# A change to a kernel

A Trainium2 kernel in Tile. Each change is traced through the code before it is run; then its result is given, and at the end why.

## The inputs

From the reference program:

~~~python
kernel_name = 'mk_xattn_ffn_d2_seqx_r8_8b9961'
~~~

The reference program's inputs, by name, type and shape:

~~~text
x: float32 [32, 64, 512]
ctx_4096: float32 [32, 64, 512]
mask_1x1xSxS2_ff0: float32 [1, 1, 64, 64]
L0_xattn_Wq_w: float32 [512, 512]
L0_xattn_Wq_b: float32 [512]
L0_xattn_Wk_w: float32 [512, 512]
L0_xattn_Wk_b: float32 [512]
L0_xattn_fn_w: float32 [512]
L0_xattn_qn_w: float32 [512]
L0_xattn_kn_w: float32 [512]
L0_ffn_c1_w: float32 [16, 512]
L0_ffn_c2_w: float32 [1792, 16]
L0_ffn_w1: float32 [1792, 512]
L0_ffn_w2t: float32 [1792, 512]
L1_xattn_Wq: float32 [4096, 512]
L1_xattn_Wk: float32 [1024, 512]
L1_xattn_Wv: float32 [1024, 512]
L1_xattn_Wo: float32 [512, 4096]
L1_xattn_q_norm_w: float32 [128]
L1_xattn_k_norm_w: float32 [128]
L1_ffn_weight: float32 [512, 512]
L1_ffn_bias: float32 [512]
L1_ffn_centroids: float32 [64, 512]
L1_ffn_assignments: int32 [512]
~~~

## The kernel

This version passes the check below. Parts that the changes do not touch are left out, as marked.

~~~python
from contextlib import ExitStack, contextmanager
import concourse.bass as bass
import concourse.tile as tile
from concourse import mybir
from concourse.masks import make_identity
from concourse._compat import with_exitstack
F32 = mybir.dt.float32
I32 = mybir.dt.int32
AF = mybir.ActivationFunctionType
ALU = mybir.AluOpType
AX = mybir.AxisListType
PSUM = bass.MemoryType.PSUM
P = 128
B = 32
S = 64
D = 512
C = D // P
NT = B * S // P
INTER = 1792
QW = 448
BLK = 32
NBQ = QW // BLK
HC = INTER // 2 // P
RANK = 16
G = 8
J = 4
HD = 128
NCL = 64
# ... lines 29 to 54 left out
):
    nc = tc.nc
    const = ctx.enter_context(tc.tile_pool(name="const", bufs=1))
    small = ctx.enter_context(tc.tile_pool(name="small", bufs=4))
    xpool = ctx.enter_context(tc.tile_pool(name="xpool", bufs=1))
    ident = const.tile([P, P], F32, name="ident")
    make_identity(nc, ident)
    ones = const.tile([P, 1], F32, name="ones")
    nc.vector.memset(ones, 1.0)
    eps5 = const.tile([P, 1], F32, name="eps5")
    nc.vector.memset(eps5, 1e-5)
    eps6 = const.tile([P, 1], F32, name="eps6")
    nc.vector.memset(eps6, 1e-6)
    down = const.tile([P, BLK], F32, name="down")
    nc.gpsimd.iota(
        down, pattern=[[-1, BLK]], base=BLK, channel_multiplier=0,
        allow_small_or_imprecise_dtypes=True,
    )
    XG = [xpool.tile([P, 4, D], F32, name=f"x_{i}", tag=f"x_{i}") for i in range(4)]
    X = [XG[t // 4][:, t % 4, :] for t in range(NT)]
    dram = ctx.enter_context(tc.tile_pool(name="dram", bufs=1, space=bass.MemoryType.DRAM))
    def ln_stats(mv, t):
        st = small.tile([P, 6], F32, name="st", tag="st")
        nc.vector.bn_stats(st, X[t])
        nc.vector.bn_aggr(mv, st)
    def ln_apply(xn, t, mean, rstd):
        nc.vector.tensor_scalar(xn, X[t], mean, rstd, ALU.subtract, ALU.mult)
    def layernorm(xn, t):
        mv = small.tile([P, 2], F32, name="mv", tag="mv")
        ln_stats(mv, t)
        rs = small.tile([P, 1], F32, name="rs", tag="rs")
        nc.scalar.activation(rs, mv[:, 1:2], AF.Sqrt, bias=eps5)
        nc.vector.reciprocal(rs, rs)
        ln_apply(xn, t, mv[:, 0:1], rs)
    def four_sums(eng, s, w11, w12, w21, w22, right, steps=(0, 1, 2, 3)):
        if right:
            pairs = ((w12, w11), (w22, s[0]), (w22, w12), (w21, s[1]))
        else:
            pairs = ((w21, w22), (s[0], w11), (w11, w21), (w12, s[1]))
        for k in steps:
            op = ALU.add if k == 0 and not right else ALU.subtract
            ins = eng.tensor_tensor(s[k], *pairs[k], op)
        return ins.ins
    ORDER = (1, 5, 6, 2, 7, 3, 4)
    UNUSED = {False: 2, True: 1}
    LEFT = {1: 0, 2: 1, 3: 7, 4: 3, 5: 4, 6: 5, 7: 6}
    RIGHT = {1: 0, 2: 2, 3: 3, 4: 7, 5: 4, 6: 5, 7: 6}
    def winograd(bank, mm, keep, put):
        b1 = bank()
        mm(1, b1, True)
        e1 = keep(0, b1)
        b2 = bank()
        mm(5, b2, True)
        e5 = keep(1, b2)
        mm(6, b1, False)
        u2 = keep(2, b1)
        b3 = bank()
        mm(2, b3, True)
        put(0, 0, b3, e1)
        mm(7, b1, False)
        put(1, 1, b1, e5)
        mm(3, b2, False)
        put(0, 1, b2, u2)
        mm(4, b1, False)
        put(1, 0, b1, None)
    def q_quarter(g, k):
        return wq1[g][:, 2 * (k % 2) : 2 * (k % 2) + 2, 256 * (k // 2) : 256 * (k // 2) + 256]
    def kv_quarter(p, k):
        return wkv1[2 * p + k % 2][:, 2 * (k // 2) : 2 * (k // 2) + 2, :]
    def o_quarter(g, k):
        return wo1[g][:, 2 * (k // 2) : 2 * (k // 2) + 2, 256 * (k % 2) : 256 * (k % 2) + 256]
    def kept(name, n):
        return [
            [dram.tile([P, 2, 256], F32, name=f"{name}_{g}_{k}", tag=f"{name}_{g}_{k}") for k in range(4)]
            for g in range(n)
        ]
    WQS, WKS, WOS = kept("wqs", G), kept("wks", G // 2), kept("wos", G)
    def transposed(ps, src):
        for c in range(C):
            nc.tensor.transpose(ps[:, c, :], src[:, c * P : (c + 1) * P], ident)
    with ExitStack() as l0:
        w1pool = l0.enter_context(tc.tile_pool(name="ffnw1", bufs=1, side="right"))
        C1R = w1pool.tile([P, C, 4, 32], F32, name="C1R")
        C2R = w1pool.tile([P, QW], F32, name="C2R")
        nc.vector.memset(C1R, 0.0)
        def place(n):
            return w1pool.tile([P, 2, QW], F32, name=n, tag=n)
        W1 = [[place(f"w1_{u}_{k}") for k in range(4)] for u in range(2)]
        for u in range(2):
            s = [place(f"w1s_{u}_{k}") for k in range(3)]
            W1[u] += [s[0], s[1], W1[u][UNUSED[True]], s[2]]
        prepool = l0.enter_context(tc.tile_pool(name="ffnprep", bufs=2, reuse_waits="tile"))
        W2S = [dram.tile([P, HC, 256], F32, name=f"w2s_{k}", tag=f"w2s_{k}") for k in range(4)]
        def prep(p, ps_t):
            xT = prepool.tile([P, C, 2 * P], F32, name=f"xT2_{p}", tag="xT2")
            for m in range(2):
                xn = prepool.tile([P, D], F32, name="xn2", tag="xn2")
                layernorm(xn, 2 * p + m)
                pt = ps_t.tile([P, C, P], F32, name="pt2", tag="pt")
                transposed(pt, xn)
                nc.scalar.copy(xT[:, :, m * P : (m + 1) * P], pt)
            pz = ps_t.tile([P, 2 * P], F32, name="pz", tag="pt")
            for c in range(C):
                nc.tensor.matmul(
                    pz, C1R[:, c].rearrange("p q r -> p (q r)"), xT[:, c, :],
                    start=c == 0, stop=c == C - 1,
                )
            z = prepool.tile([P, 2 * P], F32, name="z", tag="z", bufs=1)
            nc.scalar.copy(z, pz)
            return xT, z
        def sums(xT):
            q = [xT[:, 2 * k : 2 * k + 2, m * P : (m + 1) * P] for m in range(2) for k in range(2)]
            s = [prepool.tile([P, 2, P], F32, name=f"xs{k}", tag=f"xs{k}") for k in range(3)]
            q += [s[0], s[1], q[UNUSED[False]], s[2]]
            four_sums(nc.gpsimd, q[4:], *q[:4], False)
            return q
        with ExitStack() as pa:
            wpool = pa.enter_context(tc.tile_pool(name="l0w", bufs=1))
            wk = pa.enter_context(tc.tile_pool(name="l0work", bufs=2))
            ps_t = pa.enter_context(tc.tile_pool(name="ps_t", bufs=3, space=PSUM))
            ps_m = pa.enter_context(tc.tile_pool(name="ps_m", bufs=3, space=PSUM))
            ps_s = pa.enter_context(tc.tile_pool(name="ps_s", bufs=2, space=PSUM))
            WQ = wpool.tile([P, C, D], F32, name="WQ")
            WK = wpool.tile([P, C, D], F32, name="WK")
            bq = wpool.tile([P, D], F32, name="bq")
            bk = wpool.tile([P, D], F32, name="bk")
            fnb = wpool.tile([P, D], F32, name="fnb")
            colt = const.tile([P, 14], F32, name="colt")
            wqk = wpool.tile([P, C], F32, name="wqk")
            bmask = wpool.tile([P, P], F32, name="bmask")
# ... lines 185 to 187 left out
            def rows_of(i, ap):
                return ap[2 * i * P : (2 * i + 2) * P, :].rearrange("(a p) d -> p a d", p=P)
            def load_tokens(i):
                nc.sync.dma_start(XG[i // 2][:, 2 * (i % 2) : 2 * (i % 2) + 2, :], rows_of(i, x))
            def load_context(i):
                cn = wk.tile([P, 2, D], F32, name=f"cn_{i}", tag="cn", bufs=4)
                nc.sync.dma_start(cn, rows_of(i, cnat))
                return cn
            def load_turned(i):
                ct = wk.tile([P, C, 2 * P], F32, name=f"ct_{i}", tag="ct", bufs=2)
                nc.sync.dma_start(ct, cT[i // 2][:, :, 2 * P * (i % 2) : 2 * P * (i % 2 + 1)])
                return ct
            def norm_tokens(i, rs):
                mv = small.tile([P, 2, 2], F32, name="mv2", tag="mv2")
                for tt in range(2):
                    ln_stats(mv[:, tt, :], 2 * i + tt)
                nc.scalar.activation(rs, mv[:, :, 1], AF.Sqrt, bias=eps5)
                nc.vector.reciprocal(rs, rs)
                xn = wk.tile([P, 2, D], F32, name="xn", tag="xn")
                for tt in range(2):
                    ln_apply(xn[:, tt, :], 2 * i + tt, mv[:, tt, 0:1], rs[:, tt : tt + 1])
                return xn
            def norm_context(cn, rs):
                ss = small.tile([P, 2], F32, name="ss", tag="ss")
                for tt in range(2):
                    scr = wk.tile([P, D], F32, name="scr", tag="scr", bufs=1)
                    nc.scalar.activation(scr, cn[:, tt, :], AF.Square, accum_out=ss[:, tt : tt + 1])
                nc.scalar.activation(rs, ss, AF.Sqrt, bias=eps6, scale=1.0 / D)
                nc.vector.reciprocal(rs, rs)
            def norm(i, cn):
                rs = small.tile([P, 4], F32, name="rs4", tag="rs4")
                xn = norm_tokens(i, rs[:, 0:2])
                if i > 0:
                    norm_context(cn, rs[:, 2:4])
                return xn, rs
            def project(i, ct, xn, rs):
                kb = wk.tile([P, 2, D], F32, name=f"kb_{i}", tag="kb")
                qT = wk.tile([P, 2, C, P], F32, name=f"qT_{i}", tag="qT")
                sq = small.tile([P, 4], F32, name="sq4", tag="sq4")
                xT = wk.tile([P, 2, C, P], F32, name="xT", tag="xT")
                qb = wk.tile([P, 2, D], F32, name="qb", tag="qb", bufs=1)
                for tt in range(2):
                    pt = ps_t.tile([P, C, P], F32, name="pt", tag="pt")
# ... lines 231 to 235 left out
                for tt in range(2):
                    pk = ps_m.tile([P, D], F32, name="pk", tag="pm")
# ... lines 238 to 244 left out
                    scr = wk.tile([P, D], F32, name="scr", tag="scr", bufs=1)
                    nc.scalar.activation(scr, kb[:, tt, :], AF.Square, accum_out=sq[:, 2 + tt : 3 + tt])
                for tt in range(2):
                    pq = ps_m.tile([P, D], F32, name="pq", tag="pm")
# ... lines 249 to 251 left out
                    scr = wk.tile([P, D], F32, name="scr", tag="scr", bufs=1)
                    nc.scalar.activation(scr, qb[:, tt, :], AF.Square, accum_out=sq[:, tt : tt + 1])
                for tt in range(2):
                    pt = ps_t.tile([P, C, P], F32, name="ptq", tag="pt")
# ... lines 256 to 260 left out
            def attend0(i, cn, rs, kb, qT, sq):
                psc = ps_s.tile([P, 2, P], F32, name="psc", tag="psc")
                s1 = wk.tile([P, 2, P], F32, name="s1", tag="s1")
                for tt in range(2):
# ... lines 265 to 267 left out
                    pt = ps_t.tile([P, C, P], F32, name="ptk", tag="pt")
                    transposed(pt, kb[:, tt, :])
                    kT = wk.tile([P, C, P], F32, name="kT", tag="kT")
# ... lines 271 to 281 left out
                nm = small.tile([P, 2], F32, name="nm", tag="nm")
                nc.vector.tensor_reduce(nm, s1, AX.X, ALU.max, negate=True)
                sm = small.tile([P, 2], F32, name="sm", tag="sm")
# ... lines 285 to 290 left out
                pa_t = ps_t.tile([P, 2, P], F32, name="pa_t", tag="pt")
                for tt in range(2):
                    nc.tensor.transpose(pa_t[:, tt, :], s1[:, tt, :], ident)
                aT = wk.tile([P, 2, P], F32, name="aT", tag="aT")
                nc.scalar.copy(aT, pa_t)
                return (sm, aT), normed.ins
            def add_values(i, cn, sm, aT):
                for tt in range(2):
                    po = ps_m.tile([P, D], F32, name="po", tag="pm")
                    nc.tensor.matmul(po, aT[:, tt, :], cn[:, tt, :], start=True, stop=True)
                    xt = X[2 * i + tt]
                    nc.vector.scalar_tensor_tensor(xt, po, sm[:, tt : tt + 1], xt, ALU.mult, ALU.add)
            ct = {0: wk.tile([P, C, 2 * P], F32, name="ct_0", tag="ct", bufs=2)}
# ... lines 304 to 322 left out
            def started_behind(ins):
                n = len(nc.cur_bb.bb.instructions)
                yield
                for it in nc.cur_bb.bb.instructions[n:]:
                    if it.engine == mybir.EngineType.Pool:
                        tc.add_manual_dep(
                            it, ins.name,
                            mybir.DependencyInfo(mybir.DependencyClass.Sync, mybir.DependencyReason.DATA),
                        )
            def piece_of_w2(c):
                w = wpool.tile([P, 4, 256], F32, name=f"w2p_{c}", tag="w2p")
                s = wpool.tile([P, 3, 256], F32, name=f"w2t_{c}", tag="w2t")
                nc.sync.dma_start(w.rearrange("p (a b) d -> p a (b d)", a=2), w2[:, c : c + HC + 1 : HC, :])
                w = [w[:, k, :] for k in range(4)]
                s = [s[:, 0, :], s[:, 1, :], w[UNUSED[True]], s[:, 2, :]]
                def store():
                    for k in range(4):
                        nc.sync.dma_start(W2S[k][:, c, :], s[k])
                return lambda: four_sums(nc.gpsimd, s, *w, True), store
            NP = NT // 2
# ... lines 343 to 345 left out
            for i in range(NP + 2):
# ... lines 347 to 360 left out
                if 1 <= i < 5:
                    u, kk = (i - 1) // 2, (i - 1) % 2
                    for n in range(2):
                        nc.sync.dma_start(
                            W1[u][2 * kk + n],
                            w1[:, 2 * kk : 2 * kk + 2, (2 * u + n) * QW : (2 * u + n + 1) * QW],
# ... lines 367 to 380 left out
                if 1 <= i <= HC:
                    with started_behind(normed):
                        sum_up()
                        for n in range(*{3: (0, 2), 4: (2, 4), 5: (4, 6), 6: (6, 7), 7: (7, 8)}.get(i, (0, 0))):
                            w = W1[n // 4]
                            four_sums(nc.gpsimd, w[4:], *w[:4], True, (n % 4,))
            xT, z = prep(0, ps_t)
            xq = sums(xT)
        with ExitStack() as pb:
            wk = pb.enter_context(tc.tile_pool(name="ffnwork", bufs=2, reuse_waits="tile"))
            gpool = pb.enter_context(tc.tile_pool(name="ffng", bufs=1, reuse_waits="tile"))
            w2pool = pb.enter_context(
                tc.tile_pool(name="ffnw2", bufs=1, side="right", reuse_waits="tile")
            )
            ps_p = pb.enter_context(tc.tile_pool(name="ps_p", bufs=4, space=PSUM, reuse_waits="tile"))
            ps_t = pb.enter_context(tc.tile_pool(name="ps_t1", bufs=2, space=PSUM, reuse_waits="tile"))
            ps_i = pb.enter_context(tc.tile_pool(name="ps_i", bufs=1, space=PSUM, reuse_waits="tile"))
            W2 = [
                None if k == UNUSED[True] else w2pool.tile([P, HC, 256], F32, name=f"w2_{k}", tag=f"w2_{k}")
# ... lines 400 to 409 left out
            down_b = down[:, None, :].to_broadcast([P, 2 * NBQ, BLK])
            def chosen(z, u, m):
                pi = ps_i.tile([P, 2, 512], F32, name="pi", tag="pi")
                for n in range(2):
                    rows = slice(32 * (2 * u + n), 32 * (2 * u + n) + RANK)
                    with tc.high_priority(offset=100) if n == 1 else ExitStack():
                        nc.tensor.matmul(
                            pi[:, n, 0:QW], z[rows, m * P : (m + 1) * P], C2R[rows, :],
                            start=True, stop=True,
                        )
                pi = pi[:, :, 0:QW].rearrange("p n (a b) -> p n a b", b=BLK)
                mx = small.tile([P, 2, 2 * NBQ], F32, name="m", tag="m", bufs=2)
                nc.vector.tensor_reduce(mx[:, 0].rearrange("p (n a) -> p n a", n=2), pi, AX.X, ALU.max)
                e = wk.tile([P, 2 * NBQ, BLK], F32, name="e", tag="e", bufs=3)
                nc.vector.tensor_tensor(
                    e.rearrange("p (n a) b -> p n a b", n=2), pi,
                    mx[:, 0].rearrange("p (n a) -> p n a", n=2)[:, :, :, None].to_broadcast(
                        [P, 2, NBQ, BLK]
                    ),
                    ALU.is_equal,
                )
                nc.gpsimd.tensor_tensor(e, e, down_b, ALU.mult)
                nc.vector.tensor_reduce(mx[:, 1], e, AX.X, ALU.max)
                nc.vector.tensor_tensor(
                    e, e, mx[:, 1, :, None].to_broadcast([P, 2 * NBQ, BLK]), ALU.is_equal
                )
                return e.rearrange("p (n a) b -> p n (a b)", n=2)
            def front(xq, e, u):
                g = [gpool.tile([P, 2, QW], F32, name="g", tag="g", bufs=3) for m in range(2)]
                def mm(i, ps, first):
                    for c in range(2):
                        nc.tensor.matmul(
                            ps, xq[LEFT[i]][:, c, :], W1[u][RIGHT[i]][:, c, :],
                            start=first and c == 0, stop=c == 1, skip_group_check=True,
                        )
                def keep(n, ps):
                    h = wk.tile([P, QW], F32, name=f"hk{n}", tag="hk", bufs=3)
                    nc.scalar.copy(h, ps)
                    return h
                def put(m, n, ps, kept):
                    if (m, n) == (1, 1):
                        ps = keep(3, ps)
                    if kept is not None:
                        nc.vector.tensor_add(kept, ps, kept)
                        ps = kept
                    nc.vector.scalar_tensor_tensor(g[m][:, n, :], ps, 0.0, e[m][:, n], ALU.max, ALU.mult)
                winograd(lambda: ps_p.tile([P, QW], F32, name="ph", tag="pp"), mm, keep, put)
                return [t.rearrange("p n c -> p (n c)") for t in g]
            def turn(g, gq, u):
                for m in range(2):
                    gT = gpool.tile([P, HC, P], F32, name="gT", tag=f"gT{m}{u}")
                    for a, n in ((0, 4), (4, HC - 4)):
                        pt = ps_t.tile([P, n, P], F32, name="ptg", tag="pt")
                        for k in range(n):
                            nc.tensor.transpose(pt[:, k, :], g[m][:, (a + k) * P : (a + k + 1) * P], ident)
                        nc.scalar.copy(gT[:, a : a + n, :], pt)
                    gq[2 * m + u] = gT
            def back(p, gq, between=None):
                s = [gpool.tile([P, HC, P], F32, name=f"gs{k}", tag=f"gs{k}") for k in range(3)]
                q = gq + [s[0], s[1], gq[UNUSED[False]], s[2]]
                four_sums(nc.gpsimd, q[4:], *gq, False)
                def mm(i, ps, first):
                    for c in range(HC):
                        nc.tensor.matmul(
                            ps, q[LEFT[i]][:, c, :], W2[RIGHT[i]][:, c, :],
                            start=first and c == 0, stop=c == HC - 1, skip_group_check=True,
                        )
                    if i == ORDER[1] and between is not None:
                        between()
                def add(m, n, ps):
                    xq = X[2 * p + m][:, 256 * n : 256 * n + 256]
                    nc.vector.tensor_add(xq, xq, ps)
                def keep(n, ps):
                    add(*((0, 0), (1, 1), (0, 1))[n], ps)
                winograd(
                    lambda: ps_p.tile([P, 256], F32, name="po", tag="pp"), mm, keep,
                    lambda m, n, ps, kept: add(m, n, ps),
                )
            e = [chosen(z, 0, m) for m in range(2)]
            last = None
            for p in range(NP):
                if last is not None:
                    turn(last[1], last[0], 1)
                g = front(xq, e, 0)
                e = [chosen(z, 1, 0)]
                if last is None:
                    e.append(chosen(z, 1, 1))
                else:
                    back(p - 1, last[0], lambda: e.append(chosen(z, 1, 1)))
                if p + 1 < NP:
                    xT, z = prep(p + 1, ps_t)
                gq = [None] * 4
                turn(g, gq, 0)
                e_now = e
                if p + 1 < NP:
                    e = [chosen(z, 0, m) for m in range(2)]
                g = front(xq, e_now, 1)
                if p + 1 < NP:
                    xq = sums(xT)
                last = (gq, g)
            turn(last[1], last[0], 1)
            back(NP - 1, last[0])
    with ExitStack() as pc:
        wst = pc.enter_context(tc.tile_pool(name="l1w", bufs=1, side="right", reuse_waits="tile"))
        inputs = pc.enter_context(ExitStack())
        cpool = inputs.enter_context(tc.tile_pool(name="l1ctx", bufs=1, side="right", reuse_waits="tile"))
        wk = pc.enter_context(tc.tile_pool(name="l1work", bufs=2, reuse_waits="tile"))
        ps_j = pc.enter_context(tc.tile_pool(name="ps_j", bufs=3, space=PSUM, reuse_waits="tile"))
        ps_c = pc.enter_context(tc.tile_pool(name="ps_c", bufs=1, space=PSUM, reuse_waits="tile"))
        ps_v = pc.enter_context(tc.tile_pool(name="ps_v", bufs=1, space=PSUM, reuse_waits="tile"))
        ps_1 = pc.enter_context(tc.tile_pool(name="ps_1", bufs=2, space=PSUM, reuse_waits="tile"))
        msk = wk.tile([P, S], F32, name="msk", bufs=1)
# ... lines 522 to 524 left out
        wkc = wk.tile([P, 1], F32, name="wkc", bufs=1)
        nc.vector.tensor_mul(wkc, colt[:, 12:13], colt[:, 13:14])
        nc.vector.tensor_scalar(wkc, wkc, float(HD) ** -0.5, None, ALU.mult)
        ones32 = wk.tile([P, 32], F32, name="ones32", bufs=1)
        nc.vector.memset(ones32, 1.0)
        first_sums, context_sums, kv_products = [], [], []
        def load_weights(w_in, sums, n, T, right, tag, bufs):
            use = RIGHT if right else LEFT
            out = {
                i: wst.tile([P, 2, 256], F32, name=f"{tag}_{n}_{i}", tag=tag, bufs=bufs) for i in ORDER
# ... lines 535 to 548 left out
        def keep_sum(out, i, sums, n, right, last):
            k = (RIGHT if right else LEFT)[i] - 4
            if k >= 0:
                ins = nc.sync.dma_start(sums[n][k], out[i])
                tc.add_manual_dep(
                    ins.ins, last.ins.name,
                    mybir.DependencyInfo(mybir.DependencyClass.Sync, mybir.DependencyReason.DATA),
                    reason="stored after its use",
                )
        def bank():
            return ps_j.tile([P, 2, 256], F32, name="b", tag="pj")
        def products(out, lhs, rhs, first):
            for h in range(2):
                for c in range(2):
                    last = nc.tensor.matmul(
                        out[:, h, :], lhs(h, c), rhs(h, c),
                        start=first and h == 0 and c == 0, stop=c == 1, skip_group_check=True,
                    )
            return last
        def sbuf_keep(n, ps):
            e = wk.tile([P, 2, 256], F32, name=f"keep{n}", tag="keep", bufs=4)
            nc.scalar.copy(e, ps)
            return e
        def tokens(T):
            first = ExitStack() if T else tc.high_priority(offset=100)
            with first:
                return normed(T)
        def normed(T):
            xt = cpool.tile([P, C, 512], F32, name=f"xt_{T}", tag="xt")
            for a in range(4):
                xn = wk.tile([P, D], F32, name="xn1", tag="xn1")
                layernorm(xn, 4 * T + a)
                pt = ps_1.tile([P, C, P], F32, name="ptx", tag="p1")
# ... lines 582 to 585 left out
            s = [cpool.tile([P, 2, 256], F32, name=f"tx_{T}_{k}", tag=f"tx_{k}") for k in range(4)]
# ... lines 587 to 589 left out
        def context(T):
            ct = cpool.tile([P, C, 512], F32, name=f"ct_{T}", tag="ct")
            nc.sync.dma_start(ct, cT[T])
            v = ct.rearrange("p (h c) (t a k) -> p a h c t k", h=2, a=2, k=P)
            q = [v[:, a, h].rearrange("p c t k -> p t c k") for a in range(2) for h in range(2)]
            s = [cpool.tile([P, 2, 2, P], F32, name=f"sc_{T}_{k}", tag=f"sc_{k}") for k in range(4)]
            context_sums.append(four_sums(nc.gpsimd, s, *q, False))
            return q + s
        def project_kv(cts, gp, T):
            w = load_weights(kv_quarter, WKS, gp, T, True, "wkv", 6)
            kv = [wk.tile([P, 4, 2 * HD], F32, name=f"kv{k}", tag="kv", bufs=3) for k in range(2)]
            def mm(i, ps, first):
                last = products(ps, lambda h, c: cts[LEFT[i]][:, h, c, :], lambda h, c: w[i][:, c, :], first)
                kv_products.append(last.ins)
                if T == 0:
                    keep_sum(w, i, WKS, gp, True, last)
            def put(a, k, ps, kept):
                o = kv[k].rearrange("p (t a) c -> p a t c", a=2)[:, a]
                if kept is None:
                    nc.scalar.copy(o, ps)
                else:
                    nc.vector.tensor_add(o, ps, kept)
            winograd(bank, mm, sbuf_keep, put)
            return kv
        def project_q(xts, g, T):
            w = load_weights(q_quarter, WQS, g, T, False, "wq", 7)
            qT = wk.tile([P, 8, J, S], F32, name="qT1", tag="qT1", bufs=1)
            qsq = wk.tile([P, 8, J, S], F32, name="qsq", tag="qsq", bufs=1)
            def mm(i, ps, first):
                last = products(
                    ps, lambda h, c: w[i][:, c, h * HD : (h + 1) * HD],
                    lambda h, c: xts[RIGHT[i]][:, c, :], first,
                )
                if T == 0:
                    keep_sum(w, i, WQS, g, False, last)
            def quarter(t, hh, th):
                return t[:, 4 * th : 4 * th + 4, 2 * hh : 2 * hh + 2, :].rearrange("p b j t -> p j b t")
            def put(hh, th, ps, kept):
                o = quarter(qT, hh, th)
                ps = ps.rearrange("p j (b t) -> p j b t", t=S)
                if kept is None:
                    nc.scalar.copy(o, ps)
                else:
                    nc.vector.tensor_add(o, ps, kept.rearrange("p j (b t) -> p j b t", t=S))
                o = qT[:, 4 * th : 4 * th + 4, 2 * hh : 2 * hh + 2, :]
                nc.scalar.activation(
                    qsq[:, 4 * th : 4 * th + 4, 2 * hh : 2 * hh + 2, :], o, AF.Square
                )
            winograd(bank, mm, sbuf_keep, put)
            return qT, qsq
        def norms(kv, qsq):
            ksq = wk.tile([P, 4, HD], F32, name="ksq", tag="ksq", bufs=1)
            nc.scalar.activation(ksq, kv[:, :, 0:HD], AF.Square)
            ss = small.tile([P, 20], F32, name="ss20", tag="ss20")
            nc.vector.tensor_reduce(ss[:, 0:4], ksq, AX.X, ALU.add)
            pr = ps_1.tile([P, 512], F32, name="pr", tag="p1")
# ... lines 646 to 651 left out
            rt = wk.tile([P, 512], F32, name="rt", tag="rt", bufs=1)
            nc.scalar.activation(ss[:, 0:4], ss[:, 0:4], AF.Sqrt, bias=eps5, scale=1.0 / HD)
            nc.scalar.activation(rt, pr, AF.Sqrt, bias=eps5, scale=1.0 / HD)
            pt = ps_1.tile([P, 4, P], F32, name="prt", tag="p1")
# ... lines 656 to 663 left out
        def keys(kv, ss):
            kn = wk.tile([P, 4, HD], F32, name="kn", tag="ksq", bufs=1)
            nc.vector.tensor_mul(
                kn, kv[:, :, 0:HD], ss[:, 0:4, None].to_broadcast([P, 4, HD])
            )
            pt = ps_1.tile([P, 4, P], F32, name="ptk1", tag="p1")
            for a in range(4):
                nc.tensor.transpose(pt[:, a, :], kn[:, a, :], ident)
            kT = wk.tile([P, 512], F32, name="kT1", tag="kT1")
            nc.vector.tensor_scalar(kT, pt.rearrange("p a t -> p (a t)"), wkc, None, ALU.mult)
            return kT
        def softmax(h, qT, kT, ss):
            sc = ps_c.tile([P, 8, S], F32, name="sc", tag="sc")
# ... lines 677 to 685 left out
            pr = wk.tile([P, 8, S], F32, name="prob", tag="prob", bufs=3)
# ... lines 687 to 689 left out
            mx = small.tile([P, 2, 8], F32, name="mx", tag="mx")
# ... lines 691 to 695 left out
            def finish():
                nc.vector.tensor_reduce(mx[:, 1, :], pr, AX.X, ALU.add)
                nc.vector.reciprocal(mx[:, 1, :], mx[:, 1, :])
                nc.gpsimd.tensor_tensor(
                    pr, pr, mx[:, 1, :, None].to_broadcast([P, 8, S]), ALU.mult
                )
            return pr, finish
        def attend(oT, h, kv, pr):
            pt = ps_1.tile([P, 2, 2, P], F32, name="pta", tag="p1")
# ... lines 705 to 710 left out
            aT = wk.tile([P, 2, 2 * P], F32, name="aT1", tag="aT1", bufs=1)
            nc.scalar.copy(aT, pt.rearrange("p a b t -> p a (b t)"))
            pv = ps_v.tile([P, 2, 2, 2 * P], F32, name="pv", tag="pv")
# ... lines 714 to 723 left out
        def out_sums(oT):
            v = oT.rearrange("p (t a) (h c) k -> p a h t c k", a=2, h=2)
            q = [v[:, a, h] for a in range(2) for h in range(2)]
            s = [wk.tile([P, 2, 2, P], F32, name=f"so{k}", tag=f"so{k}", bufs=1) for k in range(4)]
            four_sums(nc.gpsimd, s, *q, False)
            return q + s
# ... lines 730 to 732 left out
            def mm(i, ps, first):
                last = products(ps, lambda h, c: ots[LEFT[i]][:, h, c, :], lambda h, c: w[i][:, c, :], first)
                if T == 0:
                    keep_sum(w, i, WOS, g, True, last)
            added = []
            def add(i, j, ps):
                added.append(nc.vector.tensor_add(xq[:, i, j], xq[:, i, j], ps).ins)
            def keep(n, ps):
                add(*((0, 0), (1, 1), (0, 1))[n], ps)
# ... lines 742 to 744 left out
        with tc.high_priority(offset=300):
# ... lines 746 to 751 left out
        last = None
        for n, (T, g) in enumerate(units):
# ... lines 754 to 760 left out
            oT = wk.tile([P, 4, J, P], F32, name="oT", tag="oT")
# ... lines 762 to 774 left out
        fpool = pc.enter_context(tc.tile_pool(name="l1ffn", bufs=1, side="right", reuse_waits="tile"))
        xT = [fpool.tile([P, C, P], F32, name=f"xT4_{t}") for t in range(NT)]
        WD = fpool.tile([P, C, D], F32, name="WD")
        CE = fpool.tile([P, C, NCL], F32, name="CE")
        bdb = wk.tile([P, D], F32, name="bdb", tag="rt", bufs=1)
        hits = fpool.tile([P, NCL], F32, name="hits")
        hit = fpool.tile([P, NT], F32, name="hit")
# ... lines 782 to 785 left out
        row = small.tile([NCL, 1], F32, name="row", tag="row", bufs=1)
# ... lines 787 to 789 left out
        asg_i = wk.tile([NCL, D], I32, name="asg_i", tag="prob", bufs=3)
        asg = wk.tile([NCL, D], F32, name="asg", tag="prob", bufs=3)
# ... lines 792 to 794 left out
        def clusters(t):
            xn = wk.tile([P, D], F32, name="xn1", tag="xn1")
            layernorm(xn, t)
            pt = ps_1.tile([P, C, P], F32, name="pt4", tag="p1")
            transposed(pt, xn)
            nc.scalar.copy(xT[t], pt)
            pl = ps_1.tile([P, NCL], F32, name="pl", tag="p1")
            for c in range(C):
                nc.tensor.matmul(pl, xT[t][:, c, :], CE[:, c, :], start=c == 0, stop=c == C - 1)
            nm = small.tile([P, 2], F32, name="nm4", tag="nm4")
            nc.vector.tensor_reduce(nm[:, 0:1], pl, AX.X, ALU.max)
            nc.vector.tensor_scalar(nm[:, 0:1], nm[:, 0:1], -10.0, None, ALU.mult)
            e = small.tile([P, NCL], F32, name="e4", tag="e4", bufs=2)
# ... lines 808 to 812 left out
        def dense(t):
            pd = ps_j.tile([P, D], F32, name="pd", tag="pj")
            for c in range(C):
                nc.tensor.matmul(pd, xT[t][:, c, :], WD[:, c, :], start=c == 0, stop=c == C - 1)
            y = wk.tile([P, D], F32, name="y", tag="keep", bufs=4)
            nc.vector.tensor_add(y, pd, bdb)
            nc.vector.scalar_tensor_tensor(y, y, hit[:, t : t + 1], X[t], ALU.mult, ALU.add)
            return y
        def choose(t, y):
            nc.vector.copy_predicated(X[t], rsel.bitcast(I32), y)
            nc.sync.dma_start(out[t * P : (t + 1) * P, :], X[t])
        EARLY = 4
# ... lines 825 to 830 left out
        pn = ps_1.tile([NCL, 1], F32, name="pn", tag="p1")
        nc.tensor.matmul(pn, hits, ones, start=True, stop=True)
        csel = small.tile([NCL, 1], F32, name="csel", tag="csel")
        nc.vector.tensor_scalar(csel, pn, 0.5, None, ALU.is_gt)
        cselb = small.tile([NCL, P], F32, name="cselb", tag="cselb", bufs=1)
        nc.vector.tensor_copy(cselb, csel.to_broadcast([NCL, P]))
        prs = ps_1.tile([P, D], F32, name="prs", tag="p1")
        nc.tensor.matmul(prs, cselb, asg, start=True, stop=True)
        rsel = wk.tile([P, D], F32, name="rsel", tag="ksq", bufs=1)
# ... lines 840 to 844 left out
def kernel(**inputs):
# ... lines 846 to 849 left out
    def rows(w):
        return w.T.reshape(-1, P, w.shape[0]).transpose(1, 0, 2)
    def by_chunk(v):
        return v.reshape(-1, P).T
# ... lines 854 to 889 left out
    for name, v in laid.items():
        v = np.ascontiguousarray(v)
        arrays[f"in_{name}"] = v
        args.append(
            nc.dram_tensor(f"in_{name}", v.shape, mybir.dt.from_np(v.dtype), kind="ExternalInput").ap()
        )
    args.append(nc.dram_tensor("out_0", (B * S, D), F32, kind="ExternalOutput").ap())
# ... lines 897 to 901 left out
~~~

## The check

Each version is built for the chip and then run in the instruction-level simulator with its race detector on. The run must end, and the outputs must be finite and agree with the reference within bounds. A version can fail by a data race, a semaphore race, a deadlock, NaN or inf, wrong values, a read of memory that it has not written, or a refusal by the build. The simulator fills memory that was never written with NaN and refuses most reads of bytes that still belong to an earlier tile. Tile gives a tile its slot at its first write; tiles of one tag take their slots in the order in which the code first writes them, while other ready work may be reordered; a deadlock over slots is found when the kernel is built.

## Change 1, to the kernel above

~~~diff
--- before.py
+++ after.py
@@ -70,6 +70,12 @@
         down, pattern=[[-1, BLK]], base=BLK, channel_multiplier=0,
         allow_small_or_imprecise_dtypes=True,
     )
+    downcol = const.tile([P, 1], F32, name="downcol")
+    for q in range(4):
+        nc.gpsimd.iota(
+            downcol[32 * q : 32 * q + 32, :], pattern=[[0, 1]], base=BLK, channel_multiplier=-1,
+            allow_small_or_imprecise_dtypes=True,
+        )
     XG = [xpool.tile([P, 4, D], F32, name=f"x_{i}", tag=f"x_{i}") for i in range(4)]
     X = [XG[t // 4][:, t % 4, :] for t in range(NT)]
     dram = ctx.enter_context(tc.tile_pool(name="dram", bufs=1, space=bass.MemoryType.DRAM))
@@ -137,18 +143,15 @@
         C1R = w1pool.tile([P, C, 4, 32], F32, name="C1R")
         C2R = w1pool.tile([P, QW], F32, name="C2R")
         nc.vector.memset(C1R, 0.0)
-        def place(n):
-            return w1pool.tile([P, 2, QW], F32, name=n, tag=n)
-        W1 = [[place(f"w1_{u}_{k}") for k in range(4)] for u in range(2)]
-        for u in range(2):
-            s = [place(f"w1s_{u}_{k}") for k in range(3)]
-            W1[u] += [s[0], s[1], W1[u][UNUSED[True]], s[2]]
+        W1 = [w1pool.tile([P, 2, 2 * QW], F32, name=f"w1_{k}", tag=f"w1_{k}") for k in range(4)]
+        w1s = [w1pool.tile([P, 2, 2 * QW], F32, name=f"w1s_{k}", tag=f"w1s_{k}") for k in range(3)]
+        W1 += [w1s[0], w1s[1], W1[UNUSED[False]], w1s[2]]
         prepool = l0.enter_context(tc.tile_pool(name="ffnprep", bufs=2, reuse_waits="tile"))
         W2S = [dram.tile([P, HC, 256], F32, name=f"w2s_{k}", tag=f"w2s_{k}") for k in range(4)]
         def prep(p, ps_t):
             xT = prepool.tile([P, C, 2 * P], F32, name=f"xT2_{p}", tag="xT2")
             for m in range(2):
-                xn = prepool.tile([P, D], F32, name="xn2", tag="xn2")
+                xn = prepool.tile([P, D], F32, name="xn2", tag="xn2", bufs=1)
                 layernorm(xn, 2 * p + m)
                 pt = ps_t.tile([P, C, P], F32, name="pt2", tag="pt")
                 transposed(pt, xn)
@@ -163,11 +166,37 @@
             nc.scalar.copy(z, pz)
             return xT, z
         def sums(xT):
-            q = [xT[:, 2 * k : 2 * k + 2, m * P : (m + 1) * P] for m in range(2) for k in range(2)]
+            q = [xT[:, 2 * k : 2 * k + 2, m * P : (m + 1) * P] for k in range(2) for m in range(2)]
             s = [prepool.tile([P, 2, P], F32, name=f"xs{k}", tag=f"xs{k}") for k in range(3)]
-            q += [s[0], s[1], q[UNUSED[False]], s[2]]
-            four_sums(nc.gpsimd, q[4:], *q[:4], False)
+            q += [s[0], s[1], q[UNUSED[True]], s[2]]
+            four_sums(nc.gpsimd, q[4:], *q[:4], True)
             return q
+        CHOICE = [dram.tile([4 * NBQ, 2 * P], F32, name=f"choice_{p}", tag=f"choice_{p}") for p in range(NT // 2)]
+        def first_largest(pi, e, choice, n):
+            w, k = n * QW, n * NBQ
+            mx = small.tile([P, k], F32, name=f"m{n}", tag=f"m{n}", bufs=2)
+            e4 = e.rearrange("p (n a b) -> p n a b", n=n, b=BLK)
+            pi = pi.rearrange("p n (a b) -> p n a b", b=BLK)
+            mx3 = mx.rearrange("p (n a) -> p n a", n=n)
+            nc.vector.tensor_reduce(mx3, pi, AX.X, ALU.max)
+            nc.vector.tensor_tensor(
+                e4, pi, mx3[:, :, :, None].to_broadcast([P, n, NBQ, BLK]), ALU.is_equal
+            )
+            e3 = e.rearrange("p (a b) -> p a b", b=BLK)
+            nc.gpsimd.tensor_tensor(e3, e3, down[:, None, :].to_broadcast([P, k, BLK]), ALU.mult)
+            nc.vector.tensor_reduce(choice, e3, AX.X, ALU.max)
+        def key_product(out, z, m, q):
+            rows = slice(32 * q, 32 * q + RANK)
+            nc.tensor.matmul(out, z[rows, m * P : (m + 1) * P], C2R[rows, :], start=True, stop=True)
+        def keep_choice(p, choices, ps_t):
+            pt = ps_t.tile([4 * NBQ, 2 * P], F32, name="ptc", tag="pt")
+            for m in range(2):
+                nc.tensor.transpose(pt[:, m * P : (m + 1) * P], choices[m], ident)
+            ct = prepool.tile([P, D], F32, name="choiceT", tag="xn2", bufs=1)[0 : 4 * NBQ, 0 : 2 * P]
+            nc.scalar.copy(ct, pt)
+            nc.sync.dma_start(CHOICE[p], ct)
+        def new_choices():
+            return [prepool.tile([P, 4 * NBQ], F32, name="choice", tag="choice", bufs=2) for _ in range(2)]
         with ExitStack() as pa:
             wpool = pa.enter_context(tc.tile_pool(name="l0w", bufs=1))
             wk = pa.enter_context(tc.tile_pool(name="l0work", bufs=2))
@@ -359,11 +388,12 @@
                         nc.sync.dma_start(C1R[:, :, q, 0:RANK], c1)
                         nc.sync.dma_start(C2R[32 * q : 32 * q + RANK, :], c2[:, q * QW : (q + 1) * QW])
                 if 1 <= i < 5:
-                    u, kk = (i - 1) // 2, (i - 1) % 2
-                    for n in range(2):
+                    cols_v = slice(QW * ((i - 1) // 2), QW * ((i - 1) // 2) + QW)
+                    for k in (2, 3) if i % 2 else (0, 1):
+                        h = 2 * QW * (k // 2)
                         nc.sync.dma_start(
-                            W1[u][2 * kk + n],
-                            w1[:, 2 * kk : 2 * kk + 2, (2 * u + n) * QW : (2 * u + n + 1) * QW],
+                            W1[k][:, :, cols_v],
+                            w1[:, 2 * (k % 2) : 2 * (k % 2) + 2, h + cols_v.start : h + cols_v.stop],
                         )
                 now = ready
                 if 0 < i < NP - 1:
@@ -382,18 +412,30 @@
                     with started_behind(normed):
                         sum_up()
                         for n in range(*{3: (0, 2), 4: (2, 4), 5: (4, 6), 6: (6, 7), 7: (7, 8)}.get(i, (0, 0))):
-                            w = W1[n // 4]
-                            four_sums(nc.gpsimd, w[4:], *w[:4], True, (n % 4,))
-            xT, z = prep(0, ps_t)
-            xq = sums(xT)
+                            w = [t[:, :, QW * (n // 4) : QW * (n // 4) + QW] for t in W1]
+                            four_sums(nc.gpsimd, w[4:], *w[:4], False, (n % 4,))
+                if i == 4:
+                    xT, z = prep(0, ps_t)
+                    choices = new_choices()
+                if 5 <= i <= NP:
+                    for q in range(2 * (i - 5), 2 * (i - 5) + 2):
+                        pi = ps_m.tile([P, 1, D], F32, name="pi0", tag="pm")[:, :, 0:QW]
+                        key_product(pi[:, 0], z, q // 4, q % 4)
+                        e = wk.tile([P, QW], F32, name="e0", tag="e0", bufs=1)
+                        first_largest(pi, e, choices[q // 4][:, NBQ * (q % 4) : NBQ * (q % 4) + NBQ], 1)
+                if i == NP:
+                    keep_choice(0, choices, ps_t)
+                    xq = sums(xT)
+            xT, z = prep(1, ps_t)
+        PARTS = ((0, 4), (4, HC - 4))
         with ExitStack() as pb:
             wk = pb.enter_context(tc.tile_pool(name="ffnwork", bufs=2, reuse_waits="tile"))
             gpool = pb.enter_context(tc.tile_pool(name="ffng", bufs=1, reuse_waits="tile"))
             w2pool = pb.enter_context(
                 tc.tile_pool(name="ffnw2", bufs=1, side="right", reuse_waits="tile")
             )
-            ps_p = pb.enter_context(tc.tile_pool(name="ps_p", bufs=4, space=PSUM, reuse_waits="tile"))
-            ps_t = pb.enter_context(tc.tile_pool(name="ps_t1", bufs=2, space=PSUM, reuse_waits="tile"))
+            ps_p = pb.enter_context(tc.tile_pool(name="ps_p", bufs=3, space=PSUM, reuse_waits="tile"))
+            ps_t = pb.enter_context(tc.tile_pool(name="ps_t1", bufs=1, space=PSUM, reuse_waits="tile"))
             ps_i = pb.enter_context(tc.tile_pool(name="ps_i", bufs=1, space=PSUM, reuse_waits="tile"))
             W2 = [
                 None if k == UNUSED[True] else w2pool.tile([P, HC, 256], F32, name=f"w2_{k}", tag=f"w2_{k}")
@@ -407,64 +449,56 @@
                     if k < 4
                     else W2S[k - 4],
                 )
-            down_b = down[:, None, :].to_broadcast([P, 2 * NBQ, BLK])
-            def chosen(z, u, m):
-                pi = ps_i.tile([P, 2, 512], F32, name="pi", tag="pi")
-                for n in range(2):
-                    rows = slice(32 * (2 * u + n), 32 * (2 * u + n) + RANK)
-                    with tc.high_priority(offset=100) if n == 1 else ExitStack():
-                        nc.tensor.matmul(
-                            pi[:, n, 0:QW], z[rows, m * P : (m + 1) * P], C2R[rows, :],
-                            start=True, stop=True,
+            def spread_choice(p, u):
+                c0, n = PARTS[u]
+                t = wk.tile([P, 2, n, 2 * P], F32, name=f"ch{u}_{p}", tag=f"ch{u}", bufs=1)
+                d = CHOICE[p].rearrange("(i j b) t -> b i j t", i=2, b=4)
+                for b in range(4):
+                    for i in range(2):
+                        nc.sync.dma_start(
+                            t[32 * b : 32 * b + 32, i],
+                            d[b : b + 1, i, c0 : c0 + n].to_broadcast([32, n, 2 * P]),
                         )
-                pi = pi[:, :, 0:QW].rearrange("p n (a b) -> p n a b", b=BLK)
-                mx = small.tile([P, 2, 2 * NBQ], F32, name="m", tag="m", bufs=2)
-                nc.vector.tensor_reduce(mx[:, 0].rearrange("p (n a) -> p n a", n=2), pi, AX.X, ALU.max)
-                e = wk.tile([P, 2 * NBQ, BLK], F32, name="e", tag="e", bufs=3)
-                nc.vector.tensor_tensor(
-                    e.rearrange("p (n a) b -> p n a b", n=2), pi,
-                    mx[:, 0].rearrange("p (n a) -> p n a", n=2)[:, :, :, None].to_broadcast(
-                        [P, 2, NBQ, BLK]
-                    ),
-                    ALU.is_equal,
-                )
-                nc.gpsimd.tensor_tensor(e, e, down_b, ALU.mult)
-                nc.vector.tensor_reduce(mx[:, 1], e, AX.X, ALU.max)
-                nc.vector.tensor_tensor(
-                    e, e, mx[:, 1, :, None].to_broadcast([P, 2 * NBQ, BLK]), ALU.is_equal
-                )
-                return e.rearrange("p (n a) b -> p n (a b)", n=2)
-            def front(xq, e, u):
-                g = [gpool.tile([P, 2, QW], F32, name="g", tag="g", bufs=3) for m in range(2)]
+                return t
+            def chosen(z, m, choice):
+                pi = ps_i.tile([P, 4, 512], F32, name="pi", tag="pi")
+                for q in range(4):
+                    with tc.high_priority(offset=100) if q else ExitStack():
+                        key_product(pi[:, q, 0:QW], z, m, q)
+                for v in range(2):
+                    first_largest(
+                        pi[:, 2 * v : 2 * v + 2, 0:QW],
+                        wk.tile([P, 2 * QW], F32, name="e", tag="e"),
+                        choice[:, 2 * NBQ * v : 2 * NBQ * v + 2 * NBQ], 2,
+                    )
+            def front(xq, gq, ch, u):
+                c0, n = PARTS[u]
+                def bank():
+                    return ps_p.tile([P, n, P], F32, name="ph", tag="pp")
                 def mm(i, ps, first):
-                    for c in range(2):
-                        nc.tensor.matmul(
-                            ps, xq[LEFT[i]][:, c, :], W1[u][RIGHT[i]][:, c, :],
-                            start=first and c == 0, stop=c == 1, skip_group_check=True,
-                        )
-                def keep(n, ps):
-                    h = wk.tile([P, QW], F32, name=f"hk{n}", tag="hk", bufs=3)
+                    for c in range(n):
+                        for d in range(2):
+                            nc.tensor.matmul(
+                                ps[:, c, :], W1[LEFT[i]][:, d, (c0 + c) * P : (c0 + c + 1) * P],
+                                xq[RIGHT[i]][:, d, :],
+                                start=first and c == 0 and d == 0, stop=d == 1, skip_group_check=True,
+                            )
+                def keep(k, ps):
+                    h = wk.tile([P, n, P], F32, name=f"hk{k}", tag="hk", bufs=3)
                     nc.scalar.copy(h, ps)
                     return h
-                def put(m, n, ps, kept):
-                    if (m, n) == (1, 1):
+                def put(i, m, ps, kept):
+                    if (i, m) == (1, 1):
                         ps = keep(3, ps)
                     if kept is not None:
-                        nc.vector.tensor_add(kept, ps, kept)
-                        ps = kept
-                    nc.vector.scalar_tensor_tensor(g[m][:, n, :], ps, 0.0, e[m][:, n], ALU.max, ALU.mult)
-                winograd(lambda: ps_p.tile([P, QW], F32, name="ph", tag="pp"), mm, keep, put)
-                return [t.rearrange("p n c -> p (n c)") for t in g]
-            def turn(g, gq, u):
-                for m in range(2):
-                    gT = gpool.tile([P, HC, P], F32, name="gT", tag=f"gT{m}{u}")
-                    for a, n in ((0, 4), (4, HC - 4)):
-                        pt = ps_t.tile([P, n, P], F32, name="ptg", tag="pt")
-                        for k in range(n):
-                            nc.tensor.transpose(pt[:, k, :], g[m][:, (a + k) * P : (a + k + 1) * P], ident)
-                        nc.scalar.copy(gT[:, a : a + n, :], pt)
-                    gq[2 * m + u] = gT
-            def back(p, gq, between=None):
+                        nc.vector.tensor_add(ps, ps, kept)
+                    g = gq[2 * m + i][:, c0 : c0 + n, :]
+                    nc.vector.scalar_tensor_tensor(
+                        g, ch[:, i, :, m * P : (m + 1) * P], downcol, ps, ALU.is_equal, ALU.mult
+                    )
+                    nc.scalar.activation(g, g, AF.Relu)
+                winograd(bank, mm, keep, put)
+            def back(p, gq, between):
                 s = [gpool.tile([P, HC, P], F32, name=f"gs{k}", tag=f"gs{k}") for k in range(3)]
                 q = gq + [s[0], s[1], gq[UNUSED[False]], s[2]]
                 four_sums(nc.gpsimd, q[4:], *gq, False)
@@ -474,8 +508,7 @@
                             ps, q[LEFT[i]][:, c, :], W2[RIGHT[i]][:, c, :],
                             start=first and c == 0, stop=c == HC - 1, skip_group_check=True,
                         )
-                    if i == ORDER[1] and between is not None:
-                        between()
+                    between(i)
                 def add(m, n, ps):
                     xq = X[2 * p + m][:, 256 * n : 256 * n + 256]
                     nc.vector.tensor_add(xq, xq, ps)
@@ -485,30 +518,36 @@
                     lambda: ps_p.tile([P, 256], F32, name="po", tag="pp"), mm, keep,
                     lambda m, n, ps, kept: add(m, n, ps),
                 )
-            e = [chosen(z, 0, m) for m in range(2)]
+            ch = {(0, u): spread_choice(0, u) for u in range(2)}
             last = None
             for p in range(NP):
+                more = p + 1 < NP
+                gq = [
+                    gpool.tile([P, HC, P], F32, name="gT", tag=f"gT{m}{i}") for m in range(2) for i in range(2)
+                ]
+                front(xq, gq, ch.pop((p, 0)), 0)
+                if more:
+                    if p:
+                        xT, z = prep(p + 1, ps_t)
+                    choices = new_choices()
+                    chosen(z, 0, choices[0])
+                def between(i):
+                    if i == ORDER[1]:
+                        chosen(z, 1, choices[1])
+                    if i == ORDER[4]:
+                        keep_choice(p + 1, choices, ps_t)
+                        ch[p + 1, 0] = spread_choice(p + 1, 0)
                 if last is not None:
-                    turn(last[1], last[0], 1)
-                g = front(xq, e, 0)
-                e = [chosen(z, 1, 0)]
-                if last is None:
-                    e.append(chosen(z, 1, 1))
+                    back(p - 1, last, between if more else lambda i: None)
                 else:
-                    back(p - 1, last[0], lambda: e.append(chosen(z, 1, 1)))
-                if p + 1 < NP:
-                    xT, z = prep(p + 1, ps_t)
-                gq = [None] * 4
-                turn(g, gq, 0)
-                e_now = e
-                if p + 1 < NP:
-                    e = [chosen(z, 0, m) for m in range(2)]
-                g = front(xq, e_now, 1)
-                if p + 1 < NP:
+                    between(ORDER[1])
+                    between(ORDER[4])
+                front(xq, gq, ch.pop((p, 1)), 1)
+                if more:
+                    ch[p + 1, 1] = spread_choice(p + 1, 1)
                     xq = sums(xT)
-                last = (gq, g)
-            turn(last[1], last[0], 1)
-            back(NP - 1, last[0])
+                last = gq
+            back(NP - 1, last, lambda i: None)
     with ExitStack() as pc:
         wst = pc.enter_context(tc.tile_pool(name="l1w", bufs=1, side="right", reuse_waits="tile"))
         inputs = pc.enter_context(ExitStack())
~~~

### Trace

1. The diff, hunk by hunk:
 - `downcol` [P,1] in `const`, filled by four iotas.
 - `W1`: seven tiles [P,2,896] replace fourteen [P,2,448], and W1 becomes the left operand. `xn2` goes to bufs=1.
 - `sums`: quarters reordered, right form. New `CHOICE` DRAM tiles, `first_largest`, `key_product`, `keep_choice`, and tag `choice` bufs=2.
 - W1 loads re-sliced, with their sums in column halves.
 - `prep(0)` moves to i=4, choices for pair 0 run at i=5..8 on tag `pm`, and `prep(1)` runs at the end.
 - PSUM: `ps_p` 4→3 slots, `ps_t` 2→1, `pi` 2→4 banks.
 - `spread_choice` (tags `ch0`, `ch1`, bufs=1), a new `chosen`, and `front` writing `gT{m}{i}` directly. `g` and `turn` are gone. `back` gets `between(i)`.
 - The pair loop is rewritten.

2. `downcol`: base 32 and channel multiplier -1 on each 32-partition slice give 32 down to 1. `down` is 32-b along the block. `first_largest` keeps the maximum of `e*down`, which is 32 minus the first matching b. Partition 32b+r of a chunk is element r of its block, so the comparison with 32-r selects the same element. All partitions are written by the four iotas.

3. Is the W1 layout right for a left operand? `W1[k]` holds inner half k//2 and contraction half k%2, because `h = 2 * QW * (k // 2)` and the rows are `2 * (k % 2)`. The left form wants w11, w12, w21, w22 in that order. Step 2 writes w11-w21 over index 2, and `LEFT` has values 0,1,7,3,4,5,6, never 2. For x, index 1 receives w22-w12 and `RIGHT` uses 0,2,3,7,4,5,6. Both are consistent.

4. Load timing: i=1 loads k=2,3 for columns 0..447, i=2 loads k=0,1, and i=3 and 4 load columns 448..895. Sums n=0,1 run at i=3, n=2,3 at i=4, and n=4..7 at i=5,6,7. Every source is written before its sum.

5. Choices: i=5 gives q=0,1, i=6 gives q=2,3, i=8 gives q=6,7, so both [P,56] tiles are full before `keep_choice` at i=8. The transpose output is [56,128] twice in one bank. Row 28i+4j+b is read by `"(i j b) t -> b i j t"`, and 2·7·4=56. Chunk j and partition group b name inner index 896i+128j+32b, which is block 28i+4j+b. This matches. The loads of C1R and C2R sit under a condition that is left out, so their timing is not settled here.

6. PSUM space: the first phase keeps 3+3+2=8 banks. The second has 3+1+4=8. A `ph` tile with n=4 fills 2 KiB, exactly one bank. Only c=0, d=0 of a first product has start. The Trainium skill's PSUM page says this clears the whole bank's bits, after which the other columns overwrite and later products add. The in-place `nc.vector.tensor_add(ps, ps, kept)` has one PSUM input and fp32 output. For (1,1) `ps` is an SBUF copy, so b1 is intact for `mm(4, b1, False)`. b3 and b2 are not reused after their in-place add.

7. SBUF growth in the second phase: +14336 for `ch0`/`ch1`, +768 for `hk`, -3584 for `e`, -10752 for `g`, and about -1.5 KiB in the prep pool. The net is near zero. The first phase gains `e0` at 1792 and loses about 1.5 KiB in the prep pool. The growth is small and the total cannot be formed.

8. `hk` has three slots for four keeps. `keep(3)` comes after put(0,0) has consumed e1, so this tag alone does not block. `ch0` is re-spread only after `front(...,0)` and `ch1` only after `front(...,1)`. `choice` is re-created after its `keep_choice`. These tags close.

9. Do the `gT` slots also close? The pool line is unchanged: `gpool = ... tc.tile_pool(name="ffng", bufs=1, ...)`. The new loop does `gpool.tile([P, HC, P], F32, name="gT", tag=f"gT{m}{i}")` with no bufs argument, so each of gT00, gT01, gT10, gT11 has one slot.
 - p=0: `front(xq, gq, ..., 0)` writes chunks 0..3 of all four, `front(..., 1)` writes chunks 4..6, then `last = gq`. No `back` has run yet.
 - p=1: four fresh tiles of the same tags are made. `front(xq, gq, ch.pop((p, 0)), 0)` is traced first, and only then `back(p - 1, last, ...)`, which reads the p=0 tiles in `four_sums(nc.gpsimd, q[4:], *gq, False)` and in its matmuls.
 The first write of the p=1 tile gT00 needs the slot of the p=0 tile gT00, whose release depends on all its accessors, those in `back(0)` included.

10. In the old loop the same tags with one slot were first written by `turn(g, gq, 0)`, traced after `back(p - 1, last[0], ...)`. The separate `g` tiles with bufs=3 carried the front's output across. Both that order and that buffer are removed.

11. Could the scheduler move `back(0)` ahead of the blocked write? Its `four_sums` can run, since the p=0 tiles are complete and the `gs` tags are free. Its first matmul, however, needs `po` of tag `pp`. Tiles of one tag are first written in code order, so the `ph` tiles of p=1 come first.
 - b1: mm(1), keep(0); b1 stays live for products 6, 7 and 4.
 - b2: mm(5), keep(1); b2 stays live for mm(3).
 - b3: mm(2), then `put(0, 0, b3, e1)`.
 All three `pp` slots are then held. The put's `scalar_tensor_tensor` reads b3 and writes `gq[0]`, tag gT00. b3 cannot be released before it. b1 waits for put(1,0), whose target gT01 also belongs to a p=0 tile that `back(0)` reads; b2 waits for put(0,1), whose target is gT10.

12. The cycle: put(0,0) of p=1 waits for the slot of p=0's gT00. That waits for `back(0)`'s mm(1), where `q[LEFT[1]]` is gq[0]. mm(1) waits for a `pp` slot. The slots wait for put(0,0), put(0,1) and put(1,0) of p=1. No member depends on timing, and no ready work outside it frees a slot. A fourth `pp` slot would not be available either, since `ps_p` is now bufs=3.

13. The remaining places: at p=0 `between(ORDER[1])` and `between(ORDER[4])` produce CHOICE[1] from the z of `prep(1)`. At p=7 `more` is False and nothing for pair 8 is made. The last `back` gets a no-op. Nothing here precedes the cycle.

14. Weighing: the arithmetic, choice mapping and accumulation bits trace as correct, and bank use fits. The one fault is the single-slot `gT` tags rewritten by pair 1 before pair 0's reader, closed by the three-slot `pp` tag. It holds on every schedule and arises during slot allocation, so the build is expected to report a deadlock before any value is computed. A space refusal in an unseen total is the lesser alternative.

Verdict before the run: it deadlocks (chance of passing: 4 in 100).

### Result

The version deadlocked.

~~~text
DeadlockException: Deadlock detected!
Tile po_1993 (needed by I-1994, InstMatmult from kernel.py::507) is waiting for a slot of tag 'pp' of pool 'ps_p' (bufs=3); all of that tag's slots are held by ph_1851, ph_1862, ph_1883.
Tile gT_1847 (needed by I-1893, InstTensorScalarPtr from kernel.py::496) is waiting for a slot of tag 'gT00' of pool 'ffng' (bufs=1); all of that tag's slots are held by gT_1634.
Tile gT_1849 (needed by I-1917, InstTensorScalarPtr from kernel.py::496) is waiting for a slot of tag 'gT10' of pool 'ffng' (bufs=1); all of that tag's slots are held by gT_1636.
Tile gT_1850 (needed by I-1906, InstTensorScalarPtr from kernel.py::496) is waiting for a slot of tag 'gT11' of pool 'ffng' (bufs=1); all of that tag's slots are held by gT_1637.
Tile gT_1848 (needed by I-1927, InstTensorScalarPtr from kernel.py::496) is waiting for a slot of tag 'gT01' of pool 'ffng' (bufs=1); all of that tag's slots are held by gT_1635.
Tile ch0_2_2058 (needed by I-2059, InstDMACopy from kernel.py::458) is waiting for a slot of tag 'ch0' of pool 'ffnwork' (bufs=1); all of that tag's slots are held by ch0_1_1758.
Tile ch1_2_2148 (needed by I-2149, InstDMACopy from kernel.py::458) is waiting for a slot of tag 'ch1' of pool 'ffnwork' (bufs=1); all of that tag's slots are held by ch1_1_1831.
Tile xT2_3_2246 (needed by I-2261, InstTensorCopy from kernel.py::158) is waiting for a slot of tag 'xT2' of pool 'ffnprep' (bufs=2); all of that tag's slots are held by xT2_1_1541, xT2_2_1929.
Tile pt2_2271 (needed by I-2272, InstMatmult from kernel.py::140) is waiting for a slot of tag 'pt' of pool 'ps_t1' (bufs=1); all of that tag's slots are held by pt2_2256.
Tile mv_3199 (needed by I-3202, InstBNStatsAggregate from kernel.py::85) is waiting for a slot of tag 'mv' (without tag= or offset=, a tile's tag is its name) of pool 'small' (bufs=4); all of that tag's slots are held by mv_2565, mv_2580, mv_2882, mv_2897.
[cut]
~~~

## Trying a fix

Steps 9 to 12 found it: po_1993 waits for `pp`, held by ph_1851, ph_1862 and ph_1883; gT_1847 waits for `gT00`, held by gT_1634. A repair must trace `back(p - 1, ...)` before pair p's first write of `gT`, without needing the space of second buffers.

~~~diff
--- before.py
+++ after.py
@@ -526,5 +526,4 @@
                     gpool.tile([P, HC, P], F32, name="gT", tag=f"gT{m}{i}") for m in range(2) for i in range(2)
                 ]
-                front(xq, gq, ch.pop((p, 0)), 0)
                 if more:
                     if p:
@@ -537,5 +536,4 @@
                     if i == ORDER[4]:
                         keep_choice(p + 1, choices, ps_t)
-                        ch[p + 1, 0] = spread_choice(p + 1, 0)
                 if last is not None:
                     back(p - 1, last, between if more else lambda i: None)
@@ -543,4 +541,7 @@
                     between(ORDER[1])
                     between(ORDER[4])
+                front(xq, gq, ch.pop((p, 0)), 0)
+                if more:
+                    ch[p + 1, 0] = spread_choice(p + 1, 0)
                 front(xq, gq, ch.pop((p, 1)), 1)
                 if more:
~~~

The `po` tiles now come before the next `ph` tiles, and `back` reads only finished `gT` tiles, so both tags drain in code order. `ch0` is spread again only after its reader. No buffer is added. The remaining risks are an unseen space total, a fault in the new first-phase work at i=4 that the deadlock hid, such as the hidden load time of `C1R`, or wrong values. The slot order itself looks sound, so a pass is likelier than not. Chance of passing: 77 in 100.

The patched version passed the check.

The patch cures the fault for the check; it was not run on a chip. It gives up tracing `front(..., 0)` ahead of `back` and the re-spread of `ch0` inside `back`; moving that spread was not tested alone. "A repair must trace" `back` first is too strong: chunks 0 to 3 of each `gT` tag could be tiles of their own with two slots. By the slot rules this would break the wait for 8192 more bytes, if space allows; it was not built. The try rested on left-out lines for the load time of `C1R`, which it named as a risk.

## Why change 1 failed

A tag's tiles take slots in code order, by the check's stated rules, and Tile frees a slot only after its tile's last accessor. The order of `front` and `back` in the code therefore decides the case. Before the change the front wrote separate `g` tiles with `bufs=3`, and `turn` wrote each `gT` tag only after the `back` that read its earlier tile.

On a chip. The build stops while the instructions are being ordered, so no program exists and nothing reaches a chip.

The trace in hindsight. The forecast before the change's run was right. Steps 9, 11 and 12 decided it. Step 10 is false in part: in the old loop `turn(g, gq, 0)` wrote only the tags gT00 and gT10, while gT01 and gT11 were written by `turn(last[1], last[0], 1)` in the next trip, before `back(p - 1, ...)` but after `back(p - 2, ...)`. Its conclusion stands, since each tag was rewritten only after the `back` that read its earlier tile. Recounted: `ch0` and `ch1` take 8192 + 6144 = 14336 bytes, and `put(0, 1)` does target gT10 and `put(1, 0)` gT01. Step 5 left the timing of the C1R and C2R loads open because their condition is not printed; the patched version keeps `prep(0)` at i=4 and passes, which settles it for the simulator. Step 7 formed no space total; the patched version adds no buffer and was built, so the change's tiles fit. The choice mapping and the operand swap of steps 2 to 5 remain in the patched version.

To carry over. When a software-pipelined loop drops a staging buffer and writes results straight into the tiles that the previous trip's consumer still reads, compare the trace position of the first write with that consumer. Then count the tag's slots together with the PSUM slots that the blocked writers hold.
